# Vector-engine rework of edge ranking, layer norm and the edge layers, with two row buffers for layers 2 and 3

A Trainium2 kernel in raw Bass, reviewed for correctness before it was run.

## The reference

~~~python
import numpy as np
import jax
import jax.numpy as jnp
def _softmax(x, axis=-1):
    return jax.nn.softmax(x, axis=axis)
def _gelu(x):
    return jax.nn.gelu(x, approximate=True)
def _silu(x):
    return jax.nn.silu(x)
def _sigmoid(x):
    return jax.nn.sigmoid(x)
def _layernorm(x, axis=-1, eps=1e-05):
    m = jnp.mean(x, axis=axis, keepdims=True)
    v = jnp.var(x, axis=axis, keepdims=True)
    return (x - m) / jnp.sqrt(v + eps)
def _scatter_add(tgt, idx, src, axis=0):
    return tgt.at[idx].add(src)
def _segment_sum(src, seg, n):
    return jax.ops.segment_sum(src, seg, n)
kernel_name = 'mk_gnn_preln_d4_gnn_r32_b36eef'
def setup_inputs(seed: int=0):
    np.random.seed(seed)
    _w = jnp.asarray
    def _rec_inputs():
        import jax
        import jax.numpy as jnp
        _gk = jax.random.key(seed)
        x = -0.000202 + 1 * jax.random.normal(jax.random.fold_in(_gk, 1), (3125, 64), jnp.float32)
        _s = jax.random.randint(jax.random.fold_in(_gk, 2), (25000,), 0, 3125, jnp.int32)
        _d = jax.random.randint(jax.random.fold_in(_gk, 3), (25000,), 0, 3125, jnp.int32)
        _loop = jnp.arange(3125, dtype=jnp.int32)
        src = jnp.concatenate([_s, _d, _loop])
        dst = jnp.concatenate([_d, _s, _loop])
        _o = jnp.argsort(dst, stable=True)
        src = src[_o]
        dst = dst[_o]
        edge_attr_64 = 9.41057e-06 + 1 * jax.random.normal(jax.random.fold_in(_gk, 12), (53125, 64), jnp.float32)
        edge_weight = jax.random.uniform(jax.random.fold_in(_gk, 13), (53125,), jnp.float32, 0.0, 1)
        node_vec1 = jax.random.uniform(jax.random.fold_in(_gk, 14), (3125, 1), jnp.float32, 0.0, 0.999993)
        node_vec1_n2 = jax.random.uniform(jax.random.fold_in(_gk, 15), (3125, 1), jnp.float32, 0.0, 0.999993)
        return (x, src, dst, edge_attr_64, edge_weight, node_vec1, node_vec1_n2)
    x, src, dst, edge_attr_64, edge_weight, node_vec1, node_vec1_n2 = _rec_inputs()
    def _L0_gnn_setup():
        import jax, jax.numpy as jnp
        import numpy as np
        K = 10
        ALPHA = 0.1
        N_NODES = 3125
        N_EDGES = 31250
        D_FEAT = 64
        key = jax.random.key(seed)
        k1, k2, k3 = jax.random.split(key, 3)
        feat = jax.random.normal(k1, (N_NODES, D_FEAT), dtype=jnp.float32)
        edge_src = jax.random.randint(k2, (N_EDGES,), 0, N_NODES, dtype=jnp.int32)
        edge_dst = jax.random.randint(k3, (N_EDGES,), 0, N_NODES, dtype=jnp.int32)
        return {'feat': feat, 'edge_src': edge_src, 'edge_dst': edge_dst}
    _L0_gnn_all = _L0_gnn_setup()
    _L0_gnn_in = {k: v for k, v in _L0_gnn_all.items() if k in ()}
    del _L0_gnn_all
    def _L1_gnn_setup():
        import jax, jax.numpy as jnp
        import numpy as np
        N_NODES = 50000
        N_EDGES = 25000
        EMB = 64
        HEADS = 4
        key = jax.random.key(seed)
        k1, k2, k3, k4, k5, k6 = jax.random.split(key, 6)
        scale = 1.0 / np.sqrt(EMB)
        return {'embeds': jax.random.normal(k1, (N_NODES, EMB), dtype=jnp.float32), 'rows': jax.random.randint(k2, (N_EDGES,), 0, N_NODES, dtype=jnp.int64), 'cols': jax.random.randint(k3, (N_EDGES,), 0, N_NODES, dtype=jnp.int64), 'qTrans': jax.random.normal(k4, (EMB, EMB), dtype=jnp.float32) * scale, 'kTrans': jax.random.normal(k5, (EMB, EMB), dtype=jnp.float32) * scale, 'vTrans': jax.random.normal(k6, (EMB, EMB), dtype=jnp.float32) * scale}
    _L1_gnn_all = _L1_gnn_setup()
    _L1_gnn_in = {k: v for k, v in _L1_gnn_all.items() if k in ('qTrans', 'kTrans', 'vTrans')}
    del _L1_gnn_all
    def _L2_gnn_setup():
        import jax, jax.numpy as jnp
        import numpy as np
        N_NODES = 50000
        N_EDGES = 25000
        D_IN = 64
        D_OUT = 64
        key = jax.random.key(seed)
        ks = jax.random.split(key, 8)
        feat = jax.random.normal(ks[0], (N_NODES, D_IN), dtype=jnp.float32)
        weight = jax.random.uniform(ks[1], (N_EDGES,), dtype=jnp.float32)
        W_self = jax.random.normal(ks[2], (D_OUT, D_IN), dtype=jnp.float32) * 0.1
        b_self = jax.random.normal(ks[3], (D_OUT,), dtype=jnp.float32) * 0.1
        W_neigh = jax.random.normal(ks[4], (D_OUT, D_IN), dtype=jnp.float32) * 0.1
        b_neigh = jax.random.normal(ks[5], (D_OUT,), dtype=jnp.float32) * 0.1
        src = jax.random.randint(ks[6], (N_EDGES,), 0, N_NODES, dtype=jnp.int64)
        dst = jax.random.randint(ks[7], (N_EDGES,), 0, N_NODES, dtype=jnp.int64)
        return {'feat': feat, 'weight': weight, 'W_self': W_self, 'b_self': b_self, 'W_neigh': W_neigh, 'b_neigh': b_neigh, 'src': src, 'dst': dst}
    _L2_gnn_all = _L2_gnn_setup()
    _L2_gnn_in = {k: v for k, v in _L2_gnn_all.items() if k in ('W_self', 'b_self', 'W_neigh', 'b_neigh')}
    del _L2_gnn_all
    def _L3_gnn_setup():
        import jax, jax.numpy as jnp
        import numpy as np
        N = 3125
        E = 100000
        D = 64
        key = jax.random.key(seed)
        k = jax.random.split(key, 7)
        weight = jax.random.normal(k[0], (N, D), dtype=jnp.float32) * 0.05
        ps_w = jax.random.normal(k[1], (1, D), dtype=jnp.float32) * 0.1
        review_feat = jax.random.normal(k[2], (E, D), dtype=jnp.float32)
        cj = jax.random.uniform(k[3], (N, 1), dtype=jnp.float32)
        ci = jax.random.uniform(k[4], (N, 1), dtype=jnp.float32)
        src = jax.random.randint(k[5], (E,), 0, N, dtype=jnp.int32)
        dst = jax.random.randint(k[6], (E,), 0, N, dtype=jnp.int32)
        return {'weight': weight, 'ps_w': ps_w, 'review_feat': review_feat, 'cj': cj, 'ci': ci, 'src': src, 'dst': dst}
    _L3_gnn_all = _L3_gnn_setup()
    _L3_gnn_in = {k: v for k, v in _L3_gnn_all.items() if k in ('ps_w',)}
    del _L3_gnn_all
    return {'x': x, 'src': src, 'dst': dst, 'edge_attr_64': edge_attr_64, 'edge_weight': edge_weight, 'node_vec1': node_vec1, 'node_vec1_n2': node_vec1_n2, 'L1_gnn_qTrans': _L1_gnn_in['qTrans'], 'L1_gnn_kTrans': _L1_gnn_in['kTrans'], 'L1_gnn_vTrans': _L1_gnn_in['vTrans'], 'L2_gnn_W_self': _L2_gnn_in['W_self'], 'L2_gnn_b_self': _L2_gnn_in['b_self'], 'L2_gnn_W_neigh': _L2_gnn_in['W_neigh'], 'L2_gnn_b_neigh': _L2_gnn_in['b_neigh'], 'L3_gnn_ps_w': _L3_gnn_in['ps_w']}
def reference(x, src, dst, edge_attr_64, edge_weight, node_vec1, node_vec1_n2, L1_gnn_qTrans, L1_gnn_kTrans, L1_gnn_vTrans, L2_gnn_W_self, L2_gnn_b_self, L2_gnn_W_neigh, L2_gnn_b_neigh, L3_gnn_ps_w):
    import jax
    import jax.numpy as jnp
    def _L0_gnn_ref(feat, edge_src, edge_dst):
        import jax, jax.numpy as jnp
        import numpy as np
        K = 10
        ALPHA = 0.1
        N_NODES = 3125
        N_EDGES = 31250
        D_FEAT = 64
        n = feat.shape[0]
        deg = jax.ops.segment_sum(jnp.ones_like(edge_dst, dtype=feat.dtype), edge_dst, num_segments=n)
        norm = jnp.power(jnp.clip(deg, 1.0, None), -0.5)[:, None]
        feat_0 = feat
        h = feat
        for _ in range(K):
            msg = h[edge_src] * norm[edge_src]
            agg = jax.ops.segment_sum(msg, edge_dst, num_segments=n)
            h = (1.0 - ALPHA) * (agg * norm) + ALPHA * feat_0
        return h
    def _L1_gnn_ref(embeds, rows, cols, qTrans, kTrans, vTrans):
        import jax, jax.numpy as jnp
        import numpy as np
        N_NODES = 50000
        N_EDGES = 25000
        EMB = 64
        HEADS = 4
        n_nodes = embeds.shape[0]
        head_dim = EMB // HEADS
        rowEmb = embeds[rows]
        colEmb = embeds[cols]
        q = (rowEmb @ qTrans).reshape(-1, HEADS, head_dim)
        k = (colEmb @ kTrans).reshape(-1, HEADS, head_dim)
        v = (colEmb @ vTrans).reshape(-1, HEADS, head_dim)
        att = jnp.einsum('ehd,ehd->eh', q, k)
        att = jnp.clip(att, -10.0, 10.0)
        expAtt = jnp.exp(att)
        attNorm = jax.ops.segment_sum(expAtt, rows, num_segments=n_nodes)[rows]
        att = expAtt / (attNorm + 1e-08)
        res = (att[:, :, None] * v).reshape(-1, EMB)
        out = jax.ops.segment_sum(res, rows, num_segments=n_nodes)
        return out
    def _L2_gnn_ref(feat, weight, W_self, b_self, W_neigh, b_neigh, src, dst):
        import jax, jax.numpy as jnp
        import numpy as np
        N_NODES = 50000
        N_EDGES = 25000
        D_IN = 64
        D_OUT = 64
        n = feat.shape[0]
        msg = feat[src] * weight[:, None]
        neigh_sum = jax.ops.segment_sum(msg, dst, num_segments=n)
        deg = jax.ops.segment_sum(jnp.ones_like(weight), dst, num_segments=n)
        h_neigh = neigh_sum / jnp.maximum(deg, 1.0)[:, None]
        rst = feat @ W_self.T + b_self + (h_neigh @ W_neigh.T + b_neigh)
        return rst
    def _L3_gnn_ref(weight, ps_w, review_feat, cj, ci, src, dst):
        import jax, jax.numpy as jnp
        import numpy as np
        N = 3125
        E = 100000
        D = 64
        feat = weight * cj
        pa = jax.nn.sigmoid(review_feat @ ps_w.T)
        msg = pa * feat[src]
        h = jax.ops.segment_sum(msg, dst, num_segments=weight.shape[0])
        return h * ci
    h = jnp.maximum(_layernorm(x, axis=-1), 0.0)
    x = x + _L0_gnn_ref(h, src, dst)
    h = jnp.maximum(_layernorm(x, axis=-1), 0.0)
    x = x + _L1_gnn_ref(h, src, dst, L1_gnn_qTrans, L1_gnn_kTrans, L1_gnn_vTrans)
    h = jnp.maximum(_layernorm(x, axis=-1), 0.0)
    x = x + _L2_gnn_ref(h, edge_weight, L2_gnn_W_self, L2_gnn_b_self, L2_gnn_W_neigh, L2_gnn_b_neigh, src, dst)
    h = jnp.maximum(_layernorm(x, axis=-1), 0.0)
    x = x + _L3_gnn_ref(h, L3_gnn_ps_w, edge_attr_64, node_vec1, node_vec1_n2, src, dst)
    return x
_drawn_inputs = setup_inputs
def setup_inputs(seed=0):
    import zlib
    import numpy as np
    out = dict(_drawn_inputs(seed))
    spreads = {}
    factors = {'edge_weight': 2.773}
    for name, (base, spread) in spreads.items():
        noise = np.random.default_rng([zlib.crc32(name.encode()), seed]).standard_normal(out[name].shape)
        drawn = base * np.exp(spread * noise) if base else spread * noise
        out[name] = jnp.asarray(drawn.astype(out[name].dtype))
    for name, factor in factors.items():
        out[name] = (out[name] * factor).astype(out[name].dtype)
    return out
~~~

## The kernel before

This version passed the check below.

Parts that the change does not touch are left out, as marked.

~~~python
import concourse.bass as bass
from concourse import mybir
from contextlib import ExitStack
F32, F16, BF16, I32 = mybir.dt.float32, mybir.dt.float16, mybir.dt.bfloat16, mybir.dt.int32
SIZE = {F32: 4, I32: 4, F16: 2, BF16: 2}
ALU, ACT, AX = mybir.AluOpType, mybir.ActivationFunctionType, mybir.AxisListType
N, E, D = 3125, 53125, 64
P = 125
T = N // P
J = E // P
HEADS, HD = 4, D // 4
M1 = D + HEADS
TB = 7
NBANK = -(-T // TB)
K0, ALPHA, EPS = 10, 0.1, 1e-5
CJ = 25
ROUND = 12582912.0
L = 128
C = T + 1
Q = T * C
QT = -(-Q // L)
GSCALE = 4096.0
CH = 4
NCH = -(-T // CH)
JT = J // T
JP = JT + 1
BT = 5
W2 = 2 * C
JH = 9
TA = 14
AG = [4] * 6 + [2]
KG = [14, 12]
SU = 5
def graph_net(nc, x, src, dst, edge_attr, edge_weight, cj, ci,
              wq, wk, wv, w_self, b_self, w_neigh, b_neigh, ps_w, out):
    ctx = ExitStack()
    with ctx:
        def sb(name, shape, dt=F32):
            return ctx.enter_context(nc.sbuf_tensor(name, shape, dt))
        def sem(name):
            return ctx.enter_context(nc.semaphore(name))
        g_table = nc.dram_tensor("g_table", [N, D], F32).ap()
        kv_table = nc.dram_tensor("kv_table", [N, 2 * D], F32).ap()
        slot_rows = nc.dram_tensor("slot_rows", [3, Q * L], BF16).ap()
        w_table = nc.dram_tensor("w_table", [L * Q, 2], F32).ap()
        edge_place = nc.dram_tensor("edge_place", [E, 3], F32).ap()
# ... lines 47 to 185 left out
        ps = ctx.enter_context(nc.psum_tensor("ps", [L, 8, 512], F32))
# ... lines 187 to 191 left out
        S = Sems()
        block = ctx.enter_context(nc.Block())
        PASSES = ["deg"] + ["l0"] * K0 + ["l1", "l2", "l3"]
        WIDTH = {"deg": 1, "l0": D, "l1": M1, "l2": D, "l3": D}
        GROUPS = {"l1": [2] * (C // 2), "l2": [7, 7, 6, 6], "l3": [7, 7, 6, 6]}
        RING = 6
        BANKS = [0, 1, 6, 7]
        PLAN = [(stage, owners[(a // per) % len(owners)], a, min(per, n - a))
# ... lines 200 to 212 left out
        def take(eng, me, stage, copy):
            for g, (name, owner, first, n) in enumerate(PLAN):
                if name == stage and owner == me:
                    eng.wait_ge(S["bank_full"], g + 1)
                    copy(first, n, BANKS[g % len(BANKS)]).then_inc(S["taken_" + me], 1)
        def all_taken(eng, stage):
            for g, (name, owner, first, n) in enumerate(PLAN):
                if name == stage and not any(p[0:2] == (stage, owner) for p in PLAN[g + 1:]):
                    eng.wait_ge(S["taken_" + owner], turn(g))
        def path(eng):
            eng.wait_ge(S["flag_ready"], 1)
            return eng.value_load(flag[0:1, 0:1], min_val=0, max_val=1)
        LAST = {"l1": 4, "l2": 3, "l3": 3}
        def tile_steps(eng, p, body):
            last = LAST[p]
            for s in range(last):
                body(s, s % 2, [k for k in range(last + 1) if k <= s])
            start = last
            if (T - start) % 2:
                body(start, start % 2, range(last + 1))
                start += 1
            with eng.Fori(0, (T - start) // 2) as i:
                for u in range(2):
                    body(i * 2 + (start + u), (start + u) % 2, range(last + 1))
            for s in range(T, T + last):
                body(s, s % 2, [k for k in range(last + 1) if s - k < T])
        @block.sync
        def _(sp):
# ... lines 241 to 253 left out
            sp.dma_start(bias2[:, D:], b_neigh.rearrange("(o f) -> o f", o=1)).then_inc(S["par_in"], 16)
            sp.dma_start(psw[:, :], ps_w.rearrange("o f -> (o f)").partition_broadcast(P)).then_inc(S["par_in"], 16)
            sp.wait_ge(S["blank_ready"], 1)
            sp.dma_start(w_table.rearrange("(r q) c -> r (q c)", r=L), blank).then_inc(S["w_cleared"], 16)
            ea_v = edge_attr.rearrange("(p j) f -> p (j f)", p=P)
            for c in range(J // CJ):
                if c >= 2:
                    sp.wait_ge(S["ea_used"], c - 1)
                sp.dma_start(hl_room[0:P, (c % 2) * CJ * D:(c % 2 + 1) * CJ * D], ea_v[:, c * CJ * D:(c + 1) * CJ * D]
                             ).then_inc(S[f"ea_in{c % 2}"], 16)
            way = path(sp)
            def load_rows(p, tables):
                sp.sem_inc(S[p + "_ohT"], 1)
                def body(d, par, on):
                    if 0 in on:
                        sp.wait_ge(S[p + "_ohT"], d + 1)
                        for e, tab in enumerate(tables):
                            sp.dma_start(rowbc[:, e], slot_rows[tab, bass.ds(d * (C * L), C * L)].partition_broadcast(P)
                                         ).then_inc(S[p + "_row"], 16)
                tile_steps(sp, p, body)
                sp.wait_ge(S[p + "_ohT"], T + 1)
            with sp.If(way < 1):
                sp.wait_ge(S["rowT_ready"], 6)
                for e in range(3):
                    full = Q // L
                    sp.dma_start(slot_rows[e, 0:full * L * L].rearrange("(c q r) -> q c r", q=L, r=L),
                                 rowT[:, e, 0:full, :]).then_inc(S["rows_out"], 16)
                    sp.dma_start(slot_rows[e, full * L * L:Q * L].rearrange("(q r) -> q r", r=L),
                                 rowT[0:Q - full * L, e, full, :]).then_inc(S["rows_out"], 16)
            with sp.Else():
                sp.dma_start(g_src, src.rearrange("(p j) -> p j", p=P)).then_inc(S["g_in"], 16)
                sp.dma_start(g_dst, dst.rearrange("(p j) -> p j", p=P)).then_inc(S["g_in"], 16)
                sp.dma_start(g_w, edge_weight.rearrange("(p j) -> p j", p=P)).then_inc(S["g_in"], 16)
# ... lines 287 to 317 left out
        def _(pool):
# ... lines 319 to 340 left out
            for c in range(J // CJ):
                chunk = ea_in[:, c % 2]
                pool.wait_ge(S[f"ea_in{c % 2}"], 16 * (c // 2 + 1))
                pool.tensor_tensor(chunk, chunk, psw[:, :].unsqueeze(1).to_broadcast([P, CJ, D]), ALU.mult).then_inc(S["ea_mult"], 1)
                pool.wait_ge(S["ea_mult"], c + 1)
                w = D // 2
# ... lines 347 to 353 left out
            def gathers(n, p):
                k = 2 if p == "l1" else 1
                pool.wait_ge(S["table_in"], 16 * (n if p == "l0" else n + 1))
                with pool.Fori(0, J) as j:
                    pool.wait_ge(S["idx_ready"], n * J + 1 + j)
                    pool.sem_inc(S["gather_turn"], 1)
                    if p == "l1":
                        pool.indirect_dma_start(rows, None, kv_table, bass.IndirectOffsetOnAxis(idx_s, 0)).then_inc(S[f"gathered{n}"], 16)
                        pool.indirect_dma_start(rows_q, None, g_table, bass.IndirectOffsetOnAxis(idx_d, 0)).then_inc(S[f"gathered{n}"], 16)
                    else:
                        pool.indirect_dma_start(rows[:, 0:D], None, g_table, bass.IndirectOffsetOnAxis(idx_s, 0)).then_inc(S[f"gathered{n}"], 16)
            with pool.If(way < 1):
                pool.wait_ge(S["pa_ready"], 1)
                pool.wait_ge(S["w_cleared"], 16)
                def place_weights(g, half, used):
# ... lines 369 to 371 left out
                    at = 0 if used is None else used
                    pool.tensor_copy(s_idx[:, half], slot_i[:, bass.ds(g * SU, SU)]).then_inc(S[f"w_copied{half}"], 1)
                    pool.tensor_copy(s_val[:, half], wpa[:, bass.ds(g * SU, SU), :]).then_inc(S[f"w_copied{half}"], 1)
                    pool.wait_ge(S[f"w_copied{half}"], at * 2 + 2)
                    pool.sem_inc(S["place_turn"], 1)
# ... lines 377 to 387 left out
                pool.sem_inc(S["w_placed"], 1)
                def layer1(s, par, on):
                    if 3 in on:
                        pool.wait_ge(S["l1_mid"], s - 2)
                        m, o = G1m[1 - par], msg1[:, 1 - par]
                        pool.tensor_tensor(o[:, :, 2 * M1:], m, o[:, :, M1:2 * M1], ALU.subtract).then_inc(S["l1_low"], 1)
                    if 2 in on:
                        pool.wait_ge(S["l1_high"], s - 1)
                        m, o = G1m[par], msg1[:, par]
                        pool.tensor_tensor(m, m, o[:, :, 0:M1], ALU.subtract).then_inc(S["l1_left"], 1)
                pool.sem_inc(S["l1_low"], 2)
                tile_steps(pool, "l1", layer1)
                for p in ("l2", "l3"):
                    def layer23(s, par, on):
                        if 2 in on:
                            pool.wait_ge(S[p + "_high"], s - 1)
# ... lines 404 to 417 left out
        def _(act):
# ... lines 419 to 421 left out
            def edge_layer(p):
# ... lines 423 to 427 left out
                act.sem_inc(S[p + "_sums"], 2)
                def body(s, par, on):
                    def rows(a, b):
                        for m in range(a, b):
                            act.wait_ge(S["l1_gath"], (s - 1) * ng + (2 * ng + m + 1))
                            if m == 0:
                                act.wait_ge(S["l1_val"], s)
                            act.activation(G1[:, 1 - par, 2 * m:2 * m + 2, :],
                                           ps[:, m % RING, 0:2 * 3 * D].rearrange("p (c f) -> p c f", c=2),
                                           ACT.Copy).then_inc(S["l1_rows"], 1)
                    if p == "l1":
                        if 1 in on:
                            rows(0, RING)
                        if 3 in on:
                            act.wait_ge(S["l1_left"], s - 2)
                            act.activation(msg1[:, 1 - par, :, M1:2 * M1], G1m[1 - par], ACT.Copy).then_inc(S["l1_mid"], 1)
                        if 2 in on:
                            act.wait_ge(S["l1_logit"], s - 1)
                            act.wait_ge(S["l1_low"], s - 1)
                            act.activation(G1m[par][:, :, D:M1], logit, ACT.Exp).then_inc(S["l1_exp"], 1)
                        if 1 in on:
                            rows(RING, ng)
                        if 2 in on:
                            act.wait_ge(S["l1_val"], s + 1)
                            act.wait_ge(S["l1_scat"], s - 1)
                            act.activation(msg1[:, par, :, 0:M1], G1m[par], ACT.Copy).then_inc(S["l1_high"], 1)
                    elif 2 in on:
                        act.wait_ge(S[p + "_rows"], (s - 1) * ng + ng)
                        act.wait_ge(S[p + "_scat"], s - 1)
                        act.activation(msg2[:, par, :, 0:D], msgf[:, par], ACT.Copy).then_inc(S[p + "_high"], 1)
                    k = LAST[p]
                    if k in on:
                        act.wait_ge(S[p + "_scat"], s - k + 3)
                        act.activation(sums[:, bass.ds(s - k, 1), 0:m1], ps[0:P, RING + (par + k) % 2, 0:m1].unsqueeze(1),
                                       ACT.Copy).then_inc(S[p + "_sums"], 1)
                tile_steps(act, p, body)
            way = path(act)
            with act.If(way < 1):
                act.dma_start(edge_place.rearrange("(p j) c -> p (j c)", p=P), place.rearrange("p j c -> p (j c)")
                              ).then_inc(S["place_out"], 16)
                act.activation(rep_s, iota_h[0:P, 0:L].unsqueeze(2).to_broadcast([P, L, JP]), ACT.Copy).then_inc(S["rep_ready"], 1)
                act.wait_ge(S["place_out"], 16)
                act.dma_start(placed, edge_place.rearrange("(b r p) c -> r b (p c)", r=BT * JT, p=P)).then_inc(S["place_back"], 16)
            std_of_var(1)
            with act.If(way < 1):
                act.wait_ge(S["ln0_done"], 1)
                act.activation(adj_rep, iota_h[:, 0:P].unsqueeze(2).to_broadcast([L, P, C]), ACT.Copy).then_inc(S["rep_ready"], 1)
                for e in range(3):
                    for hlf in range(2):
# ... lines 477 to 507 left out
            with act.If(way < 1):
                act.wait_ge(S["l0_done"], 1)
                act.activation(rep_i, iota_h[:, 0:P].unsqueeze(2).to_broadcast([L, P, C]), ACT.Copy).then_inc(S["rep_ready"], 1)
            std_of_var(3)
            take(act, "a", "l1_h", lambda t, n, b: act.activation(
# ... lines 513 to 521 left out
            with act.Else():
                with act.Fori(0, J) as j:
                    act.wait_ge(S["logit_ready"], j + 1)
                    act.activation(msg[:, D:M1], att2, ACT.Exp).then_inc(S["expd"], 1)
            std_of_var(4)
            with act.If(way < 1):
# ... lines 528 to 540 left out
        def _(vec):
# ... lines 542 to 546 left out
            class Chain:
                def __init__(self, name):
                    self.name, self.n = name, 0
                def __call__(self, ins, at=None):
                    self.n += 1
                    ins.then_inc(S[self.name], 1)
                    vec.wait_ge(S[self.name], self.n if at is None else at + self.n)
            def per_node(v):
                return v[:, :].unsqueeze(2).to_broadcast([P, T, D])
            n_norms = [0]
            def std_from_act():
                n_norms[0] += 1
                vec.wait_ge(S["std_ready"], n_norms[0])
            def layer_norm():
                step(vec.tensor_reduce(mean[:, :], xs[:, :, :], AX.X, ALU.add))
                step(vec.tensor_scalar(mean[:, :], mean[:, :], 1.0 / D, None, ALU.mult))
                step(vec.tensor_tensor(h[:, :, :], xs[:, :, :], per_node(mean), ALU.subtract))
                step(vec.tensor_tensor(base[:, :, :], h[:, :, :], h[:, :, :], ALU.mult))
                step(vec.tensor_reduce(var[:, :], base[:, :, :], AX.X, ALU.add))
                vec.tensor_scalar(var[:, :], var[:, :], 1.0 / D, EPS, ALU.mult, ALU.add).then_inc(S["var_ready"], 1)
                std_from_act()
                step(vec.reciprocal(rstd[:, :], std[:, :]))
                step(vec.tensor_tensor(h[:, :, :], h[:, :, :], per_node(rstd), ALU.mult))
                step(vec.tensor_scalar(h[:, :, :], h[:, :, :], 0.0, None, ALU.max))
            taken, chained = [0], [0]
            def gather_aggregate(p):
                n = taken[0]
                b = n * J
                k = 32 if p == "l1" else 16
                with vec.Fori(0, J) as j:
                    vec.wait_ge(S["scattered"], b + j + 1)
                    here, there, here_f = (g_src, g_dst, g_srcf) if p == "l1" else (g_dst, g_src, g_dstf)
                    vec.tensor_copy(idx_d, here[:, bass.ds(j, 1)])
                    vec.tensor_copy(idx_s, there[:, bass.ds(j, 1)]).then_inc(S["idx_ready"], 1)
                    vec.tensor_scalar(hit, node_f, here_f[:, bass.ds(j, 1)], None, ALU.is_equal).then_inc(S["hit_ready"], 1)
                    if p == "deg":
                        vec.memset(msg[:, 0:1], 1.0).then_inc(S["msg_ready"], 1)
# ... lines 584 to 587 left out
                    if p == "l2":
                        vec.tensor_scalar(msg[:, 0:D], rows[:, 0:D], g_w[:, bass.ds(j, 1)], None, ALU.mult).then_inc(S["msg_ready"], 1)
                    if p == "l3":
                        vec.tensor_scalar(msg[:, 0:D], rows[:, 0:D], g_pa[:, bass.ds(j, 1)], None, ALU.mult).then_inc(S["msg_ready"], 1)
                    if p == "l1":
                        vec.tensor_tensor(qk, rows[:, 0:D], rows_q, ALU.mult).then_inc(S["qk_step"], 1)
                        vec.wait_ge(S["qk_step"], j * 2 + 1)
                        vec.tensor_reduce(att, qk.rearrange("p (a d) -> p a d", a=HEADS), AX.X, ALU.add).then_inc(S["qk_step"], 1)
                        vec.wait_ge(S["qk_step"], j * 2 + 2)
                        vec.tensor_scalar(att2, att, -10.0, 10.0, ALU.max, ALU.min).then_inc(S["logit_ready"], 1)
                        vec.wait_ge(S["expd"], j + 1)
                        vec.tensor_tensor(msg[:, 0:D].rearrange("p (a d) -> p a d", a=HEADS),
                                          rows[:, D:].rearrange("p (a d) -> p a d", a=HEADS),
                                          msg[:, D:M1].unsqueeze(2).to_broadcast([P, HEADS, HD]), ALU.mult).then_inc(S["msg_ready"], 1)
                taken[0] += 1
                vec.wait_ge(S["scattered"], taken[0] * J + 1)
# ... lines 604 to 607 left out
                vec.wait_ge(S["acc_taken"], taken[0])
            def low_part(done, x_ap, scale, a, chain):
                vec.wait_ge(S["high_ready"], done)
                chain(vec.scalar_tensor_tensor(parts[:, :, 1, a:a + D], x_ap, scale, parts[:, :, 0, a:a + D], ALU.mult, ALU.subtract))
            tops = [0]
# ... lines 613 to 617 left out
                chain(vec.tensor_scalar(top_g[0:k, 3:4], top_g[0:k, 3:4], 1e-30, None, ALU.max))
                vec.tensor_scalar(top_g[0:k, 0:k], ident[0:k, 0:k], top_g[0:k, 3:4], None, ALU.mult).then_inc(S["top_d"], 1)
                vec.wait_ge(S["top_all"], tops[0])
                chain(vec.tensor_copy(dest, ps[:, 1, 0:k]))
            def edge_layer(p, chain):
                ng = len(GROUPS[p])
                ends = 2 if p == "l1" else 1
                lanes = sls_h if p == "l1" else dl_h
                if p == "l1":
                    vec.sem_inc(S["l1_val"], 2)
                else:
                    vec.sem_inc(S[p + "_rows"], ng)
                def body(s, par, on):
                    if 2 in on and p == "l1":
                        vec.wait_ge(S["l1_rows"], (s - 1) * ng + ng)
                        vec.tensor_tensor(prod, G1[:, par, :, 0:D], G1[:, par, :, 2 * D:], ALU.mult).then_inc(S["l1_step"], 1)
                        vec.wait_ge(S["l1_step"], (s - 2) * 3 + 1)
                        vec.tensor_reduce(logit.rearrange("p c a -> p (c a)"),
                                          prod.rearrange("p c (a d) -> p (c a) d", a=HEADS), AX.X, ALU.add).then_inc(S["l1_step"], 1)
                        vec.wait_ge(S["l1_step"], (s - 2) * 3 + 2)
                        vec.tensor_scalar(logit, logit, top_r[:, 0:1], -10.0, ALU.mult, ALU.max).then_inc(S["l1_step"], 1)
                        vec.wait_ge(S["l1_step"], (s - 2) * 3 + 3)
                        vec.tensor_scalar(logit, logit, 10.0, None, ALU.min).then_inc(S["l1_logit"], 1)
                    elif 2 in on:
                        vec.wait_ge(S[p + "_low"], s - 1)
                        c = 0
                        for m, n in enumerate(GROUPS[p]):
                            vec.wait_ge(S[p + "_gath"], (s - 2) * ng + (2 * ng + m + 1))
                            w = wsl[:, bass.ds((s - 2) * C + c, n), 0 if p == "l2" else 1]
                            vec.tensor_tensor(msgf[:, par, c:c + n, :], ps[:, m, 0:n * D].rearrange("p (c f) -> p c f", c=n),
                                              w.unsqueeze(2).to_broadcast([L, n, D]), ALU.mult).then_inc(S[p + "_rows"], 1)
                            c += n
                    if 0 in on:
                        vec.wait_ge(S[p + "_row"], (s + 1) * (16 * ends))
                        vec.wait_ge(S[p + "_gath"], s * ng + ng)
                        for e in range(ends):
                            last = vec.tensor_scalar(ohT[:, par, e], rowbc[:, e], lane[0:P, :], None, ALU.is_equal)
                        last.then_inc(S[p + "_ohT"], 1)
                    if 2 in on:
                        if p == "l1":
                            vec.wait_ge(S["l1_exp"], s - 1)
                            vec.tensor_tensor(G1m[par][:, :, 0:D].rearrange("p c (a d) -> p c a d", a=HEADS),
                                              G1[:, par, :, D:2 * D].rearrange("p c (a d) -> p c a d", a=HEADS),
                                              G1m[par][:, :, D:M1].unsqueeze(3).to_broadcast([L, C, HEADS, HD]), ALU.mult
                                              ).then_inc(S["l1_val"], 1)
                        vec.wait_ge(S[p + "_scat"], s - 1)
                        vec.tensor_tensor(ohd[:, par], rep_i, lanes[:, bass.ds((s - 2) * C, C)].unsqueeze(1).to_broadcast([L, P, C]),
                                          ALU.is_equal).then_inc(S[p + "_ohd"], 1)
                tile_steps(vec, p, body)
                vec.wait_ge(S[p + "_sums"], T + 2)
                if p == "l1":
                    chain(vec.tensor_tensor(agg[:, 0:T, :], sums[:, :, M1:2 * M1], sums[:, :, 2 * M1:], ALU.add))
                    chain(vec.tensor_tensor(agg[:, 0:T, :], agg[:, 0:T, :], sums[:, :, 0:M1], ALU.add))
                else:
                    chain(vec.tensor_tensor(agg[:, 0:T, 0:D], sums[:, :, 0:D], sums[:, :, D:2 * D], ALU.add))
            vec.wait_ge(S["idx_in"], 32)
            vec.tensor_copy(src_f, src_i)
            step(vec.tensor_copy(dst_f, dst_i))
            for f, tile, ln in ((src_f, st, s_l), (dst_f, dt_, d_l)):
                step(vec.tensor_scalar(tile, f, -float(P // 2), 1.0 / P, ALU.add, ALU.mult))
                step(vec.tensor_scalar(tile, tile, ROUND, -ROUND, ALU.add, ALU.add))
                step(vec.scalar_tensor_tensor(ln, tile, -float(P), f, ALU.mult, ALU.add))
            vec.memset(same[:, 0:1], 1.0)
            vec.tensor_tensor(same[:, 1:J], dt_[:, 1:J], dt_[:, 0:J - 1], ALU.is_equal)
            step(vec.tensor_scalar(last_run, dt_, dt_[:, J - 1:J], None, ALU.is_equal))
            for s in range(T):
                last = vec.tensor_scalar(hits[:, s, :], st, float(s), None, ALU.is_equal)
            step(last)
            step(vec.tensor_tensor(picked, hits, last_run.unsqueeze(1).to_broadcast([P, T, J]), ALU.mult))
            vec.tensor_reduce(run_end, picked, AX.X, ALU.add)
            vec.wait_ge(S["pool_step"], 13)
            vec.tensor_scalar(first_d, ident[0:P, 0:P], dt_[:, 0:1], None, ALU.mult).then_inc(S["first_d"], 1)
            vec.wait_ge(S["first_ps"], 1)
            step(vec.tensor_scalar(first_r, ps[0:P, 0, 0:P], dt_[:, J - 1:J], None, ALU.is_lt))
            step(vec.tensor_tensor(first_r, first_r, earlier, ALU.mult))
            vec.tensor_reduce(bad[:, 0:1], first_r, AX.X, ALU.add)
            step(vec.tensor_scalar(link_m, ps[0:P, 0, 0:P], dt_[:, J - 1:J], None, ALU.is_equal))
            vec.tensor_tensor(link_m, link_m, earlier, ALU.mult).then_inc(S["link_ready"], 1)
            vec.wait_ge(S["carry_ps"], 1)
            step(vec.tensor_copy(carry, ps[0:P, 1, 0:T]))
            for s in range(T):
                last = vec.tensor_tensor_scan(runs[:, s, :], same, hits[:, s, :], carry[:, s:s + 1], ALU.mult, ALU.add)
            step(last)
            step(vec.tensor_tensor(picked, hits, runs, ALU.mult))
            step(vec.tensor_reduce(rank, picked.rearrange("p s j -> p j s"), AX.X, ALU.add))
            step(vec.tensor_scalar(rank, rank, -1.0, None, ALU.add))
            vec.tensor_scalar(over, rank, float(L), None, ALU.is_ge)
            step(vec.tensor_tensor(tmp_j, dt_, st, ALU.not_equal))
            step(vec.tensor_tensor(tmp_j, tmp_j, over, ALU.mult))
            step(vec.tensor_reduce(bad[:, 1:2], tmp_j, AX.X, ALU.add))
            step(vec.tensor_scalar(tmp_j, rank, 2.0 * L, None, ALU.is_ge))
            step(vec.tensor_reduce(bad[:, 2:3], tmp_j, AX.X, ALU.add))
            step(vec.tensor_tensor(tmp_j[:, 1:J], dt_[:, 1:J], dt_[:, 0:J - 1], ALU.is_lt))
            step(vec.tensor_reduce(bad[:, 3:4], tmp_j[:, 1:J], AX.X, ALU.add))
            step(vec.tensor_copy(first_t, edge_i))
            step(vec.tensor_scalar(first_t, first_t, -float(JH * P + P * JT // 2), 1.0 / (P * JT), ALU.add, ALU.mult))
            step(vec.tensor_scalar(first_t, first_t, ROUND, -ROUND, ALU.add, ALU.add))
            step(vec.tensor_scalar(first_t, first_t, 0.0, float(T - 2), ALU.max, ALU.min))
            step(vec.tensor_tensor(tmp_j, dt_, first_t, ALU.subtract))
            step(vec.scalar_tensor_tensor(tmp_j, tmp_j, -1.0, tmp_j, ALU.add, ALU.mult))
            step(vec.tensor_reduce(bad[:, 4:5], tmp_j, AX.X, ALU.add))
            vec.tensor_reduce(run_end[:, 0:1], bad, AX.X, ALU.add).then_inc(S["bad_ready"], 1)
            vec.wait_ge(S["bad_ps"], 1)
            step(vec.tensor_scalar(flag[:, :], ps[0:1, 2, 0:1], 1.0, None, ALU.min))
# ... lines 722 to 741 left out
            with vec.If(way < 1):
# ... lines 743 to 754 left out
                def sort_tile(t, par):
                    def over(tab, n):
                        return tab[:, bass.ds(t, 1), :].to_broadcast([P, n, JP])
                    vec.wait_ge(S["to_slot"], t + 1)
                    vec.tensor_tensor(hit_col, rep_s[:, 0:W2, :], over(col_c, W2), ALU.is_equal).then_inc(S["hit_col"], 1)
                    vec.wait_ge(S["sorted"], t + 1)
                    vec.tensor_tensor(to_lane[:, par], rep_s, over(lane_c, L), ALU.is_equal).then_inc(S["to_lane"], 1)
                    vec.wait_ge(S["hit_col"], t + 1)
                    vec.tensor_tensor(to_col[:, par], hit_col, over(load_c, W2), ALU.mult).then_inc(S["to_slot"], 1)
# ... lines 764 to 788 left out
                def one_hots(d, half):
                    c, n = sum(KG[:half]), KG[half]
                    for e, lanes in enumerate((sl_h, dl_h)):
                        vec.tensor_tensor(adj_oh[half][e], adj_rep[:, :, c:c + n],
                                          lanes[:, bass.ds(d * C + c, n)].unsqueeze(1).to_broadcast([L, P, n]),
                                          ALU.is_equal).then_inc(S["adj_oh"], 1)
                def finish(d, used):
                    vec.wait_ge(S["adj_mm"], used)
                    vec.tensor_copy(adj[:, T - 1, bass.ds(d * P, P)], ps[0:P, 6, 0:P]).then_inc(S["adj_last"], 1)
                    vec.tensor_copy(deg[:, bass.ds(d, 1)], ps[0:P, 7, 0:1])
                    vec.wait_ge(S["adj_last"], d + 1)
# ... lines 800 to 814 left out
            with vec.Else():
# ... lines 816 to 823 left out
                for c in range(J // CJ):
                    vec.wait_ge(S[f"g_ea_in{c % 2}"], 16 * (c // 2 + 1))
                    ea_c = ea[:, c % 2].rearrange("p (j f) -> p j f", j=CJ)
                    gen(vec.tensor_tensor(ea_c, ea_c, psw[:, :].unsqueeze(1).to_broadcast([P, CJ, D]), ALU.mult))
                    vec.tensor_reduce(g_z[:, c * CJ:(c + 1) * CJ], ea_c, AX.X, ALU.add).then_inc(S["g_ea_used"], 1)
                vec.wait_ge(S["g_ea_used"], J // CJ)
                vec.sem_inc(S["g_z_ready"], 1)
# ... lines 831 to 867 left out
            with vec.Else():
                gen(vec.tensor_scalar(coef[:, :], norm[:, :], 1 - ALPHA, None, ALU.mult))
                for it in range(K0):
                    vec.tensor_tensor(h[:, :, :], h[:, :, :], per_node(norm), ALU.mult).then_inc(S["table_ready"], 1)
                    gather_aggregate("l0")
                    gen(vec.tensor_tensor(h[:, :, :], agg[:, 0:T, 0:D], per_node(coef), ALU.mult))
# ... lines 874 to 882 left out
            with vec.If(way < 1):
# ... lines 884 to 891 left out
                    low_part(i + 1, kvs[:, :, i * D:(i + 1) * D], top_r[0:P, i:i + 1], i * D, fast)
                vec.wait_ge(S["rep_ready"], 3)
                fast(vec.tensor_tensor(top_r[:, 0:1], top[:, 0:1], top[:, 1:2], ALU.mult))
                fast(vec.tensor_scalar(top_r[:, 0:1], top_r[:, 0:1], GSCALE ** -2, None, ALU.mult))
                vec.sem_inc(S["parts_ready"], 1)
                edge_layer("l1", fast)
                fast(vec.tensor_scalar(agg[:, 0:T, 0:D], agg[:, 0:T, 0:D], top[0:P, 2:3], 1 / GSCALE, ALU.mult, ALU.mult))
            with vec.Else():
                vec.sem_inc(S["table_ready"], 1)
                gather_aggregate("l1")
            step(vec.tensor_scalar(agg[:, 0:T, D:M1], agg[:, 0:T, D:M1], 1e-8, None, ALU.add))
            step(vec.reciprocal(agg[:, 0:T, D:M1], agg[:, 0:T, D:M1]))
            for a in range(HEADS):
                last = vec.tensor_tensor(h[:, :, a * HD:(a + 1) * HD], agg[:, 0:T, a * HD:(a + 1) * HD],
                                         agg[:, 0:T, D + a:D + a + 1].to_broadcast([P, T, HD]), ALU.mult)
            step(last)
            step(vec.tensor_tensor(xs[:, :, :], xs[:, :, :], h[:, :, :], ALU.add))
            layer_norm()
            with vec.If(way < 1):
                vec.sem_inc(S["scaled"], 1)
                low_part(4, h, GSCALE, 0, fast)
                vec.sem_inc(S["parts_ready"], 1)
                vec.wait_ge(S["wsl_in"], 16)
                fast(vec.tensor_reduce(top_r[:, 0:1], wsl[:, :, 0], AX.X, ALU.max, apply_absolute_value=True))
                spread_top(L, 1, top[:, 0:1], fast)
                fast(vec.reciprocal(top_r[:, 0:1], top[:, 0:1]))
                fast(vec.tensor_scalar(wsl[:, :, 0], wsl[:, :, 0], top_r[:, 0:1], None, ALU.mult))
                edge_layer("l2", fast)
# ... lines 920 to 953 left out
        def _(pe):
# ... lines 955 to 974 left out
                pe.wait_ge(S["top_d"], i)
                pe.matmul(ps[:, 1, 0:k], ones[0:k, :], top_g[0:k, 0:k], start=True, stop=True).then_inc(S["top_all"], 1)
            def edge_layer(p, n_parts):
                groups = GROUPS[p]
                ng = len(groups)
                w = 3 * D if p == "l1" else D
                m1 = 3 * M1 if p == "l1" else 2 * D
                pe.sem_inc(S[p + "_gath"], 2 * ng)
                pe.sem_inc(S[p + "_scat"], 2)
                pe.wait_ge(S["parts_ready"], n_parts)
                def gather(t, par, m, c, n):
                    if m == 0:
                        pe.wait_ge(S[p + "_ohT"], t + 2)
                    prev = m - RING + 1 + ng if m >= RING else max(k for k in range(ng) if k % RING == m) + 1
                    pe.wait_ge(S[p + "_rows"], t * ng + prev)
                    for k in range(c, c + n):
                        o = (k - c) * w
                        a, b = (D, 3 * D) if p == "l1" else (0, D)
                        for i in range(2):
                            rhs = parts[:, k, i, a:b] if k < T else \
                                parts[:, bass.ds(t, 1), i, a:b].rearrange("p t f -> p (t f)")
                            last = pe.matmul(ps[:, m % RING, o:o + b - a], ohT[:, par, 0, k * L:(k + 1) * L], rhs,
                                             start=(i == 0), stop=(i == 1))
                        if p == "l1":
                            for i in range(2):
                                rhs = parts[:, bass.ds(t, 1), i, 0:D].rearrange("p t f -> p (t f)")
                                last = pe.matmul(ps[:, m % RING, o + 2 * D:o + w], ohT[:, par, 1, k * L:(k + 1) * L], rhs,
                                                 start=(i == 0), stop=(i == 1))
                    last.then_inc(S[p + "_gath"], 1)
                def scatter(t, par, c, n):
                    if c == 0:
                        pe.wait_ge(S[p + "_ohd"], t + 1)
                        pe.wait_ge(S[p + "_low"], t + 3)
                        pe.wait_ge(S[p + "_sums"], t + 1)
# ... lines 1009 to 1012 left out
                    if c + n == C:
                        last.then_inc(S[p + "_scat"], 1)
                def body(s, par, on):
                    c = 0
                    for m, n in enumerate(groups):
# ... lines 1018 to 1028 left out
            pe.wait_ge(S["link_ready"], 1)
            pe.matmul(ps[0:P, 1, 0:T], link_m, run_end, start=True, stop=True).then_inc(S["carry_ps"], 1)
            pe.wait_ge(S["bad_ready"], 1)
            pe.matmul(ps[0:1, 2, 0:1], run_end[:, 0:1], ones[0:P, 0:1], start=True, stop=True).then_inc(S["bad_ps"], 1)
            way = path(pe)
            with pe.If(way < 1):
# ... lines 1035 to 1158 left out
_INS = ['x', 'src', 'dst', 'edge_attr_64', 'edge_weight', 'node_vec1', 'node_vec1_n2', 'L1_gnn_qTrans',
        'L1_gnn_kTrans', 'L1_gnn_vTrans', 'L2_gnn_W_self', 'L2_gnn_b_self', 'L2_gnn_W_neigh',
        'L2_gnn_b_neigh', 'L3_gnn_ps_w']
def kernel(**inputs):
# ... lines 1163 to 1168 left out
    for name in _INS:
        a = _np.ascontiguousarray(inputs[name])
        arrays[f"in_{name}_dram"] = a
        args.append(nc.dram_tensor(f"in_{name}_dram", a.shape, _mybir.dt.from_np(a.dtype), kind="ExternalInput").ap())
    args.append(nc.dram_tensor("out_dram", (N, D), F32, kind="ExternalOutput").ap())
# ... lines 1174 to 1177 left out
~~~

## The change

The change shortens the Vector engine's critical path. Slow `tensor_reduce` passes over `picked` become folding adds, with a short reduce left for the run counts. Layer norm's scale and relu become one instruction, and the per-head division becomes one 4-D multiply. In layer 1 the one-hot builds fill the waits of the logit chain, and layers 2 and 3 alternate between two `rowbc` rooms so that a row load runs one tile ahead.

~~~diff
--- before.py
+++ after.py
@@ -222,8 +222,9 @@
         def path(eng):
             eng.wait_ge(S["flag_ready"], 1)
             return eng.value_load(flag[0:1, 0:1], min_val=0, max_val=1)
         LAST = {"l1": 4, "l2": 3, "l3": 3}
+        ROOMS = {"l1": 1, "l2": 2, "l3": 2}
         def tile_steps(eng, p, body):
             last = LAST[p]
             for s in range(last):
                 body(s, s % 2, [k for k in range(last + 1) if k <= s])
@@ -262,17 +263,19 @@
                 sp.dma_start(hl_room[0:P, (c % 2) * CJ * D:(c % 2 + 1) * CJ * D], ea_v[:, c * CJ * D:(c + 1) * CJ * D]
                              ).then_inc(S[f"ea_in{c % 2}"], 16)
             way = path(sp)
             def load_rows(p, tables):
-                sp.sem_inc(S[p + "_ohT"], 1)
+                free = ROOMS[p]
+                sp.sem_inc(S[p + "_ohT"], free)
                 def body(d, par, on):
                     if 0 in on:
                         sp.wait_ge(S[p + "_ohT"], d + 1)
                         for e, tab in enumerate(tables):
-                            sp.dma_start(rowbc[:, e], slot_rows[tab, bass.ds(d * (C * L), C * L)].partition_broadcast(P)
-                                         ).then_inc(S[p + "_row"], 16)
+                            room = e if p == "l1" else par
+                            sp.dma_start(rowbc[:, room], slot_rows[tab, bass.ds(d * (C * L), C * L)].partition_broadcast(P)
+                                         ).then_inc(S[p + ("_row" if p == "l1" else f"_row{par}")], 16)
                 tile_steps(sp, p, body)
-                sp.wait_ge(S[p + "_ohT"], T + 1)
+                sp.wait_ge(S[p + "_ohT"], T + free)
             with sp.If(way < 1):
                 sp.wait_ge(S["rowT_ready"], 6)
                 for e in range(3):
                     full = Q // L
@@ -565,10 +568,9 @@
                 step(vec.tensor_reduce(var[:, :], base[:, :, :], AX.X, ALU.add))
                 vec.tensor_scalar(var[:, :], var[:, :], 1.0 / D, EPS, ALU.mult, ALU.add).then_inc(S["var_ready"], 1)
                 std_from_act()
                 step(vec.reciprocal(rstd[:, :], std[:, :]))
-                step(vec.tensor_tensor(h[:, :, :], h[:, :, :], per_node(rstd), ALU.mult))
-                step(vec.tensor_scalar(h[:, :, :], h[:, :, :], 0.0, None, ALU.max))
+                step(vec.scalar_tensor_tensor(h[:, :, :], h[:, :, :], 0.0, per_node(rstd), ALU.max, ALU.mult))
             taken, chained = [0], [0]
             def gather_aggregate(p):
                 n = taken[0]
                 b = n * J
@@ -626,20 +628,47 @@
                 if p == "l1":
                     vec.sem_inc(S["l1_val"], 2)
                 else:
                     vec.sem_inc(S[p + "_rows"], ng)
-                def body(s, par, on):
-                    if 2 in on and p == "l1":
+                def ohT_of(s, par, e):
+                    if e == 0:
+                        vec.wait_ge(S[p + "_gath"], s * ng + ng)
+                        if p == "l1":
+                            vec.wait_ge(S["l1_row"], (s + 1) * (16 * ends))
+                        else:
+                            vec.wait_ge(S[p + f"_row{par}"], s * 8 + (16 - 8 * par))
+                    done = vec.tensor_scalar(ohT[:, par, e], rowbc[:, e if p == "l1" else par], lane[0:P, :], None, ALU.is_equal)
+                    if e == ends - 1:
+                        done.then_inc(S[p + "_ohT"], 1)
+                def ohd_of(s, par):
+                    vec.wait_ge(S[p + "_scat"], s - 1)
+                    vec.tensor_tensor(ohd[:, par], rep_i, lanes[:, bass.ds((s - 2) * C, C)].unsqueeze(1).to_broadcast([L, P, C]),
+                                      ALU.is_equal).then_inc(S[p + "_ohd"], 1)
+                def layer1(s, par, on):
+                    if 2 in on:
                         vec.wait_ge(S["l1_rows"], (s - 1) * ng + ng)
                         vec.tensor_tensor(prod, G1[:, par, :, 0:D], G1[:, par, :, 2 * D:], ALU.mult).then_inc(S["l1_step"], 1)
+                    if 0 in on:
+                        ohT_of(s, par, 0)
+                    if 2 in on:
                         vec.wait_ge(S["l1_step"], (s - 2) * 3 + 1)
                         vec.tensor_reduce(logit.rearrange("p c a -> p (c a)"),
                                           prod.rearrange("p c (a d) -> p (c a) d", a=HEADS), AX.X, ALU.add).then_inc(S["l1_step"], 1)
+                    if 0 in on:
+                        ohT_of(s, par, 1)
+                    if 2 in on:
                         vec.wait_ge(S["l1_step"], (s - 2) * 3 + 2)
                         vec.tensor_scalar(logit, logit, top_r[:, 0:1], -10.0, ALU.mult, ALU.max).then_inc(S["l1_step"], 1)
                         vec.wait_ge(S["l1_step"], (s - 2) * 3 + 3)
                         vec.tensor_scalar(logit, logit, 10.0, None, ALU.min).then_inc(S["l1_logit"], 1)
-                    elif 2 in on:
+                        ohd_of(s, par)
+                        vec.wait_ge(S["l1_exp"], s - 1)
+                        vec.tensor_tensor(G1m[par][:, :, 0:D].rearrange("p c (a d) -> p c a d", a=HEADS),
+                                          G1[:, par, :, D:2 * D].rearrange("p c (a d) -> p c a d", a=HEADS),
+                                          G1m[par][:, :, D:M1].unsqueeze(3).to_broadcast([L, C, HEADS, HD]), ALU.mult
+                                          ).then_inc(S["l1_val"], 1)
+                def layer23(s, par, on):
+                    if 2 in on:
                         vec.wait_ge(S[p + "_low"], s - 1)
                         c = 0
                         for m, n in enumerate(GROUPS[p]):
                             vec.wait_ge(S[p + "_gath"], (s - 2) * ng + (2 * ng + m + 1))
@@ -647,24 +676,12 @@
                             vec.tensor_tensor(msgf[:, par, c:c + n, :], ps[:, m, 0:n * D].rearrange("p (c f) -> p c f", c=n),
                                               w.unsqueeze(2).to_broadcast([L, n, D]), ALU.mult).then_inc(S[p + "_rows"], 1)
                             c += n
                     if 0 in on:
-                        vec.wait_ge(S[p + "_row"], (s + 1) * (16 * ends))
-                        vec.wait_ge(S[p + "_gath"], s * ng + ng)
-                        for e in range(ends):
-                            last = vec.tensor_scalar(ohT[:, par, e], rowbc[:, e], lane[0:P, :], None, ALU.is_equal)
-                        last.then_inc(S[p + "_ohT"], 1)
+                        ohT_of(s, par, 0)
                     if 2 in on:
-                        if p == "l1":
-                            vec.wait_ge(S["l1_exp"], s - 1)
-                            vec.tensor_tensor(G1m[par][:, :, 0:D].rearrange("p c (a d) -> p c a d", a=HEADS),
-                                              G1[:, par, :, D:2 * D].rearrange("p c (a d) -> p c a d", a=HEADS),
-                                              G1m[par][:, :, D:M1].unsqueeze(3).to_broadcast([L, C, HEADS, HD]), ALU.mult
-                                              ).then_inc(S["l1_val"], 1)
-                        vec.wait_ge(S[p + "_scat"], s - 1)
-                        vec.tensor_tensor(ohd[:, par], rep_i, lanes[:, bass.ds((s - 2) * C, C)].unsqueeze(1).to_broadcast([L, P, C]),
-                                          ALU.is_equal).then_inc(S[p + "_ohd"], 1)
-                tile_steps(vec, p, body)
+                        ohd_of(s, par)
+                tile_steps(vec, p, layer1 if p == "l1" else layer23)
                 vec.wait_ge(S[p + "_sums"], T + 2)
                 if p == "l1":
                     chain(vec.tensor_tensor(agg[:, 0:T, :], sums[:, :, M1:2 * M1], sums[:, :, 2 * M1:], ALU.add))
                     chain(vec.tensor_tensor(agg[:, 0:T, :], agg[:, 0:T, :], sums[:, :, 0:M1], ALU.add))
@@ -683,9 +700,14 @@
             for s in range(T):
                 last = vec.tensor_scalar(hits[:, s, :], st, float(s), None, ALU.is_equal)
             step(last)
             step(vec.tensor_tensor(picked, hits, last_run.unsqueeze(1).to_broadcast([P, T, J]), ALU.mult))
-            vec.tensor_reduce(run_end, picked, AX.X, ALU.add)
+            n = J // 2
+            while n > 50:
+                step(vec.tensor_tensor(picked[:, :, 0:n], picked[:, :, 0:n], picked[:, :, n:2 * n], ALU.add))
+                n //= 2
+            step(vec.tensor_reduce(run_end, picked[:, :, 0:2 * n], AX.X, ALU.add))
+            vec.tensor_tensor(run_end, run_end, picked[:, :, J - 1], ALU.add)
             vec.wait_ge(S["pool_step"], 13)
             vec.tensor_scalar(first_d, ident[0:P, 0:P], dt_[:, 0:1], None, ALU.mult).then_inc(S["first_d"], 1)
             vec.wait_ge(S["first_ps"], 1)
             step(vec.tensor_scalar(first_r, ps[0:P, 0, 0:P], dt_[:, J - 1:J], None, ALU.is_lt))
@@ -698,10 +720,15 @@
             for s in range(T):
                 last = vec.tensor_tensor_scan(runs[:, s, :], same, hits[:, s, :], carry[:, s:s + 1], ALU.mult, ALU.add)
             step(last)
             step(vec.tensor_tensor(picked, hits, runs, ALU.mult))
-            step(vec.tensor_reduce(rank, picked.rearrange("p s j -> p j s"), AX.X, ALU.add))
-            step(vec.tensor_scalar(rank, rank, -1.0, None, ALU.add))
+            n = T // 2
+            while n >= 3:
+                step(vec.tensor_tensor(picked[:, 0:n, :], picked[:, 0:n, :], picked[:, n:2 * n, :], ALU.add))
+                n //= 2
+            for s in (1, 2):
+                step(vec.tensor_tensor(picked[:, 0, :], picked[:, 0, :], picked[:, s, :], ALU.add))
+            step(vec.scalar_tensor_tensor(rank, picked[:, 0, :], -1.0, picked[:, T - 1, :], ALU.add, ALU.add))
             vec.tensor_scalar(over, rank, float(L), None, ALU.is_ge)
             step(vec.tensor_tensor(tmp_j, dt_, st, ALU.not_equal))
             step(vec.tensor_tensor(tmp_j, tmp_j, over, ALU.mult))
             step(vec.tensor_reduce(bad[:, 1:2], tmp_j, AX.X, ALU.add))
@@ -900,12 +927,11 @@
                 vec.sem_inc(S["table_ready"], 1)
                 gather_aggregate("l1")
             step(vec.tensor_scalar(agg[:, 0:T, D:M1], agg[:, 0:T, D:M1], 1e-8, None, ALU.add))
             step(vec.reciprocal(agg[:, 0:T, D:M1], agg[:, 0:T, D:M1]))
-            for a in range(HEADS):
-                last = vec.tensor_tensor(h[:, :, a * HD:(a + 1) * HD], agg[:, 0:T, a * HD:(a + 1) * HD],
-                                         agg[:, 0:T, D + a:D + a + 1].to_broadcast([P, T, HD]), ALU.mult)
-            step(last)
+            step(vec.tensor_tensor(h[:, :, :].rearrange("p t (a d) -> p t a d", a=HEADS),
+                                   agg[:, 0:T, 0:D].rearrange("p t (a d) -> p t a d", a=HEADS),
+                                   agg[:, 0:T, D:M1].unsqueeze(3).to_broadcast([P, T, HEADS, HD]), ALU.mult))
             step(vec.tensor_tensor(xs[:, :, :], xs[:, :, :], h[:, :, :], ALU.add))
             layer_norm()
             with vec.If(way < 1):
                 vec.sem_inc(S["scaled"], 1)
@@ -983,9 +1009,9 @@
                 pe.sem_inc(S[p + "_scat"], 2)
                 pe.wait_ge(S["parts_ready"], n_parts)
                 def gather(t, par, m, c, n):
                     if m == 0:
-                        pe.wait_ge(S[p + "_ohT"], t + 2)
+                        pe.wait_ge(S[p + "_ohT"], t + (ROOMS[p] + 1))
                     prev = m - RING + 1 + ng if m >= RING else max(k for k in range(ng) if k % RING == m) + 1
                     pe.wait_ge(S[p + "_rows"], t * ng + prev)
                     for k in range(c, c + n):
                         o = (k - c) * w
~~~

## The check

The check is the build for the chip, then a run in the instruction-level simulator with its race detector on. The run must end, and the outputs must be finite and agree with the reference within bounds. The ways it can end:

A. it passes
B. a data race: two accesses to the same memory (SBUF, PSUM or DRAM) that nothing orders, a PSUM bank conflict among them
C. a semaphore race: a wait that different increments can meet, or an increment or clear that is not ordered with a wait and can change what the wait sees
D. deadlock or hang: instructions wait on each other for ever, whether the build finds the cycle, the simulator stops, or the run times out
E. NaN or inf turns up in an output or on the way
F. wrong values: finite, but they differ from the reference by more than the check allows
G. a read of memory that was never written or still holds another tile's data, or an access out of bounds
H. the build refuses the kernel: no space, an operand or instruction that the hardware rules do not allow, or a check of the builder such as low-precision accumulation
I. the chip stops the program with an error

## The review, before the run

**Run-count fold (riskiest, worked with numbers).** `picked` is [125, 25, 425], since J = 53125/125 = 425. The loop starts at `n = J // 2` = 212 and runs `while n > 50`.
- n = 212: columns 212..423 fold into 0..211. Then n = 106.
- n = 106: columns 106..211 fold into 0..105. Then n = 53.
- n = 53: columns 53..105 fold into 0..52, leaving 53 live columns. Then n = 26 and the loop ends.

The reduce reads `picked[:, :, 0:2 * n]`, which is columns 0..51. Column 52 is live and is never added. The odd-tail line adds only `picked[:, :, J - 1]`, column 424. Column 52 holds original columns 52, 105, 158, 211, 264, 317, 370 and 423, so up to eight edges per partition vanish from `run_end`.

**Consequence.** A destination tile has about 2125 edges, so it spans about five partitions. `last_run` is then all ones in most partitions, and about 8 of 425 edges go missing. `link_m` and `run_end` form `carry`, which seeds `tensor_tensor_scan`. The first edges of the next partition therefore repeat ranks already given to the last edges of the previous one. Two edges share a slot, so the sorted lane numbers and placed weights are wrong for several hundred edges over the graph.

The guard does not catch this. `bad` tests for ranks that are too large (`is_ge` L or 2L), and these are too small. Expected pair counts are about 80 off the diagonal (limit 128) and about 205 on it (limit 256), so the fast path should still be taken. The corrupted placement feeds all four layers.

**Rank fold.** T = 25 gives n = 12, 6, 3, leaving rows 0..2. Rows 1 and 2 are added explicitly, and row 24 enters through `scalar_tensor_tensor` with the -1. This is correct, and each fold is wrapped in `step`.

**Row rooms, layers 2 and 3.** SP adds 2 to `_ohT` and waits for d+1, so tile 2 waits for the vector's compare of tile 0. The vector's wait `s * 8 + (16 - 8 * par)` gives 16, 16, 32, 32 for s = 0..3, matching one 16 per room visit. PE waits for t+3, which is two credits plus tiles 0..t. The final wait is T+2 = 27 = 2+25. Each room has its own semaphore, and its next DMA starts only after the previous wait was met. `par` matches the parity of `s` inside the `Fori`. Layer 1 already used both rooms, and SP drains `_ohT` before leaving it. An overlay of room 1 in the hidden allocation cannot be ruled out, but nothing visible suggests one.

**Layer 1 order.** `l1_rows >= s*ng` already implies that the gather of tile s-2 is done, so the earlier `l1_gath` wait adds no cycle. The row DMA for tile s needs only the compare of step s-1. `ohd_of` waits for the scatter of tile s-4. By then `l1_logit` has been issued, so ACT can reach exp and the remaining row copies. `l1_step` counts stay at three per tile. `_ohT` is incremented only after both one-hots.

**Layer norm.** The result is max(h, 0)·rstd with rstd > 0, equal to the old form. Operand order matches other `scalar_tensor_tensor` calls.

**Head division.** The [125, 25, 4, 16] pattern has three free dimensions, like the existing layer-1 value multiply.

**In-place folds.** Output and second input are disjoint. Folded counts stay at 8 or below, so dtype does not matter. `run_end` is rewritten before the vector increments `link_ready`, which PE waits on.

**NaN and races.** Lost edges give zero sums guarded by 1e-8 and by clipped degrees, so values stay finite. Colliding slots come from the end of one partition and the start of the next, so they fall in distant weight-placement groups. A write race there is unlikely.

The place that deserves the least trust is `picked[:, :, 0:2 * n]` after the loop.

Chances: A 4%, B 3%, C 1%, D 2%, E 2%, F 85%, G 1%, H 1%, I 1%.

Forecast: F.

## The result

The version gave wrong values.

~~~text
output 0 (3125, 64): relative error 5.283e-02 (under 2e-2 is asked for); farthest at (200, 61): 3.4183478355407715 for 6.680659294128418
~~~

## The repair

A later version passed the same check. Against the failing version:

~~~diff
--- before.py
+++ after.py
@@ -695,23 +695,23 @@
                 step(vec.tensor_scalar(tile, tile, ROUND, -ROUND, ALU.add, ALU.add))
                 step(vec.scalar_tensor_tensor(ln, tile, -float(P), f, ALU.mult, ALU.add))
             vec.memset(same[:, 0:1], 1.0)
             vec.tensor_tensor(same[:, 1:J], dt_[:, 1:J], dt_[:, 0:J - 1], ALU.is_equal)
             step(vec.tensor_scalar(last_run, dt_, dt_[:, J - 1:J], None, ALU.is_equal))
             for s in range(T):
                 last = vec.tensor_scalar(hits[:, s, :], st, float(s), None, ALU.is_equal)
             step(last)
             step(vec.tensor_tensor(picked, hits, last_run.unsqueeze(1).to_broadcast([P, T, J]), ALU.mult))
-            n = J // 2
-            while n > 50:
+            n = J - 1
+            while n % 2 == 0:
+                n //= 2
                 step(vec.tensor_tensor(picked[:, :, 0:n], picked[:, :, 0:n], picked[:, :, n:2 * n], ALU.add))
-                n //= 2
-            step(vec.tensor_reduce(run_end, picked[:, :, 0:2 * n], AX.X, ALU.add))
+            step(vec.tensor_reduce(run_end, picked[:, :, 0:n], AX.X, ALU.add))
             vec.tensor_tensor(run_end, run_end, picked[:, :, J - 1], ALU.add)
             vec.wait_ge(S["pool_step"], 13)
             vec.tensor_scalar(first_d, ident[0:P, 0:P], dt_[:, 0:1], None, ALU.mult).then_inc(S["first_d"], 1)
             vec.wait_ge(S["first_ps"], 1)
             step(vec.tensor_scalar(first_r, ps[0:P, 0, 0:P], dt_[:, J - 1:J], None, ALU.is_lt))
             step(vec.tensor_tensor(first_r, first_r, earlier, ALU.mult))
             vec.tensor_reduce(bad[:, 0:1], first_r, AX.X, ALU.add)
             step(vec.tensor_scalar(link_m, ps[0:P, 0, 0:P], dt_[:, J - 1:J], None, ALU.is_equal))
             vec.tensor_tensor(link_m, link_m, earlier, ALU.mult).then_inc(S["link_ready"], 1)
~~~

## Why

**The lines.** The run-count reduction was rewritten as a halving fold:

`n = J // 2`
`while n > 50:`
`step(vec.tensor_tensor(picked[:, :, 0:n], picked[:, :, 0:n], picked[:, :, n:2 * n], ALU.add))`
`n //= 2`

It ends with `step(vec.tensor_reduce(run_end, picked[:, :, 0:2 * n], AX.X, ALU.add))` and an addition of `picked[:, :, J - 1]`.

**The arithmetic.** J is 53125 / 125 = 425.

- First trip, n = 212: columns 212..423 go into 0..211, and n becomes 106.
- Second trip, n = 106: columns 106..211 go into 0..105, and n becomes 53.
- Third trip, n = 53: columns 53..105 go into 0..52, so 53 columns are live. Then `n //= 2` makes n 26.

The loop ends, and the reduce reads 2 * 26 = 52 columns, 0..51. Column 52 is lost. It holds the sum of original columns 52, 105, 158, 211, 264, 317, 370 and 423. The tail line restores only column 424. The bound `2 * n` recovers the live width only when that width is even, and 53 is odd.

**How it reaches the output.** `run_end` counts, for each source tile, the edges in a partition's last destination run. The matmul of `link_m` with `run_end` gives `carry`, which seeds `tensor_tensor_scan`. A count that is too small starts the next linked partition's ranks too low, so its first edges repeat ranks already given to the previous partition's last edges. A full partition loses 8 of its 425 edges from these counts.

The guard does not see this. `over` tests `rank` against L with `is_ge`, and `bad[:, 2:3]` tests against 2L with `is_ge`; both look only for ranks that are too large. The result is finite and wrong. That fits a relative error of 5.283e-02 against 2e-2, with the worst element at 3.418 where 6.681 was expected.

**The repair.** It starts at `n = J - 1` = 424, halves before folding, and continues only `while n % 2 == 0`. The folds run at n = 212, 106 and 53, then stop because 53 is odd. The reduce reads `picked[:, :, 0:n]`, all 53 live columns, and the unchanged tail line adds column 424. Every column is counted once. This cures the fault and hides nothing from the check.

The repair touches only this block. The rank fold, the merged layer norm, the head division, the layer 1 order and the two `rowbc` rooms are the same in the version that passed, so none of them causes the failure.

**What is not settled.** The lines that turn ranks into slots are partly left out, so what exactly happens when two edges claim one slot is not shown. The message does not say how many edges were affected, nor which path `flag` chose. A wrong result points to the fast path, since no visible line of the general path reads `rank`.

## On a chip

Yes: the column is dropped by the slice bounds fixed when the kernel is built, so a chip would compute the same short counts, and wrong values are to be expected from it. This rests on the code; no chip run is shown.

## The review in hindsight

The review was right. The deciding step was to write out each trip of the fold and compare the live width after the last one, 53, with the slice the reduce reads, `picked[:, :, 0:2 * n]`, which is 52 columns. It then followed `run_end` through `carry` to the ranks and noted that the tests of `rank` behind `bad` look for ranks that are too large, so the loss would appear as wrong values.

Two small flaws remain. "Folded counts stay at 8 or below, so dtype does not matter" covers only the run-count fold. The rank fold adds entries of `picked` that hold running counts, expected to reach about 205 on the diagonal by the review's own estimate. That fold is still safe, because each edge has one nonzero row among the 25, so the folds only add zeros to a value `picked` already held.

The statement that "sorted lane numbers and placed weights are wrong" describes steps that are partly in left-out lines. It is a sound inference, but neither the visible code nor the message proves it in that detail.

## What to carry to other kernels

When a long reduction is replaced by a halving fold, write down the live width after every trip for the actual size and compare it with the range that the final reduce reads. Floor division drops an element at every odd width, so a tail term for the first odd size does not cover an odd width reached later: 425 leaves a tail, and so does 53. Check also whether any guard would notice a result that is too small, since a guard that tests only an upper limit lets an undercount through.
